# A change to a kernel

A Trainium2 kernel in Tile for eight cores. Each change is traced through the code before it is run; then its result is given, and at the end why.

## The inputs

From the reference program:

~~~python
kernel_name = 'mk_adj_preln_d2_adj_r2_f35004'
~~~

The reference program's inputs, by name, type and shape, before any split over the cores:

~~~text
x: bfloat16 [128, 64, 384]
adj: bfloat16 [128, 64, 64]
L0_gnn_Wl: bfloat16 [2, 384, 384]
L0_gnn_bl: bfloat16 [2, 384]
L0_gnn_Ws: bfloat16 [2, 384, 384]
L0_gnn_bs: bfloat16 [2, 384]
L0_gnn_Wr: bfloat16 [2, 384, 384]
L0_gnn_br: bfloat16 [2, 384]
L0_gnn_ln_w: bfloat16 [2, 384]
L0_gnn_ln_b: bfloat16 [2, 384]
L1_gnn_W_left: bfloat16 [384, 384]
L1_gnn_b_left: bfloat16 [384]
L1_gnn_W_self: bfloat16 [384, 384]
L1_gnn_b_self: bfloat16 [384]
L1_gnn_W_right: bfloat16 [384, 384]
L1_gnn_b_right: bfloat16 [384]
L1_gnn_gamma: bfloat16 [384]
L1_gnn_beta: bfloat16 [384]
~~~

## The kernel

This version passes the check below.

~~~python
import concourse.bass as bass
import concourse.tile as tile
from concourse import mybir
from concourse.kernels.custom_comms.operand import get_peer_info
from concourse.libnrt import PhysicalAddress
from concourse.replica_groups import logical_to_physical_core_id
F32 = mybir.dt.float32
BF16 = mybir.dt.bfloat16
ALU = mybir.AluOpType
ACTF = mybir.ActivationFunctionType
AX = mybir.AxisListType
ENG = mybir.EngineType
P = 128
D = 384
S = 64
NT = 8
GT = 2
NG = NT // GT
DE = D + 2
HW = 392
DS = D // 8
SCALE = float(1.0 / (384.0 ** 0.5))
EA, EB = 1.0073184967041016e-05, 1.6808509826660156e-05
def input_shard_spec():
    c = ("core_a", "core_b", "hbm")
    return {
        "x": (c, None, None),
        "adj": (c, None, None),
        "L1_gnn_W_left": (None, c),
        "L1_gnn_W_self": (None, c),
        "L1_gnn_W_right": (None, c),
    }
def bidx(l, k):
    return k * 2 + l if l < 2 else 6 + k
def kernel(tc, ins, outs):
    nc = tc.nc
    x, adj, out = ins["x"], ins["adj"], outs[0]
    w0src = [ins["L0_gnn_Wl"], ins["L0_gnn_Ws"], ins["L0_gnn_Wr"]]
    w2src = [ins["L1_gnn_W_left"], ins["L1_gnn_W_self"], ins["L1_gnn_W_right"]]
    pid = nc.sync.partition_id()
    with (
        tc.sbuf_pool(name="const", bufs=1) as cst,
        tc.sbuf_pool(name="work", bufs=2) as wk,
        tc.psum_pool(name="pproj", bufs=3) as pproj,
        tc.psum_pool(name="pctx", bufs=1) as pctx,
        tc.psum_pool(name="pu", bufs=1) as pu,
        tc.psum_pool(name="ptr", bufs=2) as ptr,
    ):
        xv = x[:].flatten_outer_dims().rearrange("(t p) d -> p t d", p=P)
        x0 = cst.tile([P, GT, D], BF16, name="x0")
        xr = cst.tile([P, NT - GT, D], BF16, name="xr")
        xt = [x0] + [xr[:, GT * (g - 1) : GT * g, :] for g in range(1, NG)]
        nc.sync.dma_start(out=x0[:], in_=xv[:, 0:GT, :])
        wn = {}
        def load_w(k):
            w_ = cst.tile([P, 3, D], BF16, name=f"wn{k}")
            nc.sync.dma_start(out=w_[:], in_=w0src[k][0].rearrange("(c p) d -> p c d", p=P))
            wn[k] = w_
        wsl = cst.tile([P, 2, 3, 3, DS], BF16, name="wsl")
        def load_rows(t_, r, src):
            nc.sync.dma_start(out=t_[r : r + src.shape[0], :], in_=src)
        adjn = cst.tile([S, 16, S], BF16, name="adjn")
        ident = cst.tile([P, P], BF16, name="ident")
        tri = cst.tile([P, 3, S], BF16, name="tri")
        bA = cst.tile([P, D], BF16, name="bA")
        bB = cst.tile([P, D], BF16, name="bB")
        nc.vector.memset(ident[:], 1.0)
        nc.vector.memset(tri[:], 1.0)
        nc.vector.memset(bA[:], 0.0)
        nc.vector.memset(bB[:], 0.0)
        load_w(1)
        load_w(0)
        for r, nm in ((0, "L0_gnn_bl"), (2, "L0_gnn_bs"), (4, "L0_gnn_br")):
            load_rows(bA, r, ins[nm][:, :])
        load_w(2)
        nc.sync.dma_start(out=adjn[:], in_=adj.rearrange("g i j -> i g j"))
        nc.sync.dma_start(out=xr[:], in_=xv[:, GT:NT, :])
        for k in (1, 0, 2):
            nc.sync.dma_start(
                out=wsl[:, 0, k], in_=w0src[k][1, :, bass.ds(pid * DS, DS)].rearrange("(c p) d -> p c d", p=P)
            )
        for k in (1, 0, 2):
            nc.sync.dma_start(out=wsl[:, 1, k], in_=w2src[k][:, :].rearrange("(c p) d -> p c d", p=P))
        for r, nm in ((3, "L0_gnn_ln_w"), (5, "L0_gnn_ln_b")):
            load_rows(bB, r, ins[nm][:, :])
        for r, nm in ((0, "L1_gnn_b_left"), (1, "L1_gnn_b_self"), (2, "L1_gnn_b_right")):
            load_rows(bB, r, ins[nm][:].unsqueeze(0))
        gbc = {}
        for nm, src in (
            ("g1", ins["L0_gnn_ln_w"][1]),
            ("b1", ins["L0_gnn_ln_b"][1]),
            ("g2", ins["L1_gnn_gamma"][:]),
            ("b2", ins["L1_gnn_beta"][:]),
        ):
            t_ = cst.tile([P, D], BF16, name=f"bc_{nm}")
            nc.sync.dma_start(out=t_[:], in_=src.partition_broadcast(P))
            gbc[nm] = t_
        every = [cst.tile([P, 8, GT * D], BF16, name=f"every{g}") for g in range(NG)]
        mine = [cst.tile([P, GT, D], BF16, name=f"mine{g}") for g in range(NG)]
        x2p = [cst.tile([P, GT, D], BF16, name=f"x2p{g}") for g in range(NG)]
        istk = cst.tile([P, S], BF16, name="istk")
        bdneg = cst.tile([P, P], BF16, name="bdneg")
        epsz = cst.tile([P, 2], BF16, name="epsz")
        mean1 = cst.tile([P, 1], BF16, name="mean1")
        nhalf = cst.tile([P, GT], F32, name="nhalf")
        H = [cst.tile([P, GT, 3, HW], BF16, name=f"H{i}") for i in range(2)]
        adjp = cst.tile([S, NG, 2, 2, S], BF16, name="adjp")
        wT = [cst.tile([P, 3, 3, D], BF16, name=f"wT{l}") for l in range(3)]
        wsh = [cst.tile([DS, 3, D], BF16, name=f"wsh{l}") for l in range(2)]
        bbc = {l: cst.tile([P, 3, D], BF16, name=f"bb{l}") for l in range(3)}
        bAc = cst.tile([P, D], BF16, name="bAc")
        bBc = cst.tile([P, D], BF16, name="bBc")
        gf = cst.tile([P, 3, 8], F32, name="gf")
        M3 = {a: [cst.tile([P, GT, 3, S], BF16, name=f"M3{a}{g}") for g in range(NG)] for a in "NP"}
        aT = {a: cst.tile([P, NT, S], BF16, name=f"aT{a}") for a in "NP"}
        def consts_first():
            nc.vector.memset(mean1[:], 1.0)
            nc.vector.memset(nhalf[:], -0.5)
            nc.gpsimd.affine_select(
                out=ident[:], in_=ident[:], pattern=[[-1, P]], compare_op=ALU.is_equal,
                fill=0.0, base=0, channel_multiplier=1,
            )
            for h in range(2):
                sl = slice(h * S, (h + 1) * S)
                nc.gpsimd.affine_select(
                    out=tri[sl, 0, :], in_=tri[sl, 0, :], pattern=[[-1, S]], compare_op=ALU.is_gt,
                    fill=0.0, base=0, channel_multiplier=1,
                )
                nc.gpsimd.affine_select(
                    out=tri[sl, 2, :], in_=tri[sl, 2, :], pattern=[[1, S]], compare_op=ALU.is_gt,
                    fill=0.0, base=0, channel_multiplier=-1,
                )
            nc.vector.memset(bdneg[:], 0.0)
            for h in range(2):
                sl = slice(h * S, (h + 1) * S)
                nc.vector.memset(bdneg[sl, sl], -1.0)
            nc.vector.memset(epsz[:, 0:1], 1e-10 * EA)
            nc.vector.memset(epsz[:, 1:2], 1e-10 * EB)
            for h_ in H:
                nc.vector.memset(h_[:, :, :, D : D + 1], EA)
                nc.vector.memset(h_[:, :, :, D + 1 : D + 2], EB)
            nc.vector.tensor_tensor(out=istk[:], in0=ident[:, 0:S], in1=ident[:, S:P], op=ALU.add)
            nc.vector.tensor_copy(tri[:, 1, :], istk[:])
        def rstd_of(v, n):
            r = wk.tile([P, n], F32, tag="rstd", bufs=4, name="rstd")
            nc.gpsimd.tensor_tensor(out=r[:], in0=v, in1=nhalf[:, 0:n], op=ALU.pow)
            return r
        nrm = {}
        done = set()
        def ln_chain(key, src, at=0, on_dve=False):
            d = {}
            def stats(t):
                if t == 0:
                    d["st"] = wk.tile([P, GT, 6], F32, tag="bnst", bufs=3, name="bnst")
                    d["mv"] = wk.tile([P, GT, 2], F32, tag="mv", bufs=4, name="mv")
                nc.vector.bn_stats(out=d["st"][:, t, :], in_=src[:, t, :])
            def finish():
                for t in range(GT):
                    nc.vector.bn_aggr(out=d["mv"][:, t, :], in_=d["st"][:, t, :])
                v = wk.tile([P, GT], F32, tag="v", bufs=3, name="v")
                nc.vector.tensor_scalar(out=v[:], in0=d["mv"][:, :, 1], scalar1=1e-5, scalar2=None, op0=ALU.add)
                d["r"] = rstd_of(v[:], GT)
                d["nm"] = wk.tile([P, GT], F32, tag="nm", bufs=3, name="nm")
                nrm[key] = wk.tile([P, GT, D], BF16, tag="nrm", bufs=6, name="nrm")
            def norm_dve():
                for t in range(GT):
                    nc.vector.tensor_scalar(
                        out=nrm[key][:, t, :], in0=src[:, t, :], scalar1=d["mv"][:, t, 0:1], scalar2=d["r"][:, t : t + 1],
                        op0=ALU.subtract, op1=ALU.mult,
                    )
                done.add(key)
            def shift():
                nc.vector.scalar_tensor_tensor(
                    out=d["nm"][:], in0=d["mv"][:, :, 0], scalar=-1.0, in1=d["r"][:], op0=ALU.mult, op1=ALU.mult
                )
            def norm_act():
                for t in range(GT):
                    nc.scalar.activation(
                        out=nrm[key][:, t, :], in_=src[:, t, :], func=ACTF.Identity,
                        scale=d["r"][:, t : t + 1], bias=d["nm"][:, t : t + 1],
                    )
                done.add(key)
            head = [("V", at, 0.47, lambda: stats(0)), ("V", at, 0.47, lambda: stats(1)), ("V", at, 0.25, finish)]
            if on_dve:
                return head + [("V", at, 0.6, norm_dve)]
            return head + [("V", at, 0.07, shift), ("A", at, 0.83, norm_act)]
        def transpose_relu(n_, affine):
            hT = wk.tile([P, GT, 3, P], BF16, tag="hT", bufs=3, name="hT")
            for t in range(GT):
                tp = ptr.tile([P, 3, P], BF16, tag="tr", name="tr")
                for c in range(3):
                    nc.tensor.transpose(tp[:, c, :], n_[:, t, c::3], ident[:])
                if affine:
                    for c in range(3):
                        nc.scalar.activation(
                            out=hT[:, t, c, :], in_=tp[:, c], func=ACTF.Relu, bias=gf[:, c, 5:6], scale=gf[:, c, 3:4],
                        )
                else:
                    nc.scalar.activation(out=hT[:, t], in_=tp[:], func=ACTF.Relu)
            return hT
        def prep_units(k, on_act):
            d = {}
            def mean():
                mps = ptr.tile([P, 3], F32, tag="tr", name="wmean")
                for c in range(3):
                    for e in range(3):
                        nc.tensor.matmul(
                            mps[:, c : c + 1], lhsT=wn[k][:, e, c::3], rhs=mean1[:],
                            start=(c == 0 and e == 0), stop=(e == 2), skip_group_check=True,
                        )
                d["m"] = wk.tile([P, 3], F32, tag="wms", bufs=3, name="wms")
                if on_act:
                    nc.scalar.mul(d["m"][:], mps[:], -1.0 / D)
                else:
                    nc.vector.tensor_scalar(out=d["m"][:], in0=mps[:], scalar1=-1.0 / D, scalar2=None, op0=ALU.mult)
            def unit(c):
                if c == 0:
                    mean()
                tp = ptr.tile([P, D], BF16, tag="tr", name="wtr")
                for e in range(3):
                    nc.tensor.transpose(tp[:, e * P : (e + 1) * P], wn[k][:, e, c::3], ident[:])
                m_ = d["m"][:, c : c + 1]
                if on_act:
                    nc.scalar.activation(out=wT[0][:, c, k, :], in_=tp[:], func=ACTF.Identity, bias=m_)
                else:
                    nc.vector.tensor_scalar(out=wT[0][:, c, k, :], in0=tp[:], scalar1=m_, scalar2=None, op0=ALU.add)
            return [lambda c=c: unit(c) for c in range(3)]
        def prep_share(l):
            mps = ptr.tile([DS, 3], F32, tag="tr", name="smean")
            for k in range(3):
                for e in range(3):
                    nc.tensor.matmul(
                        mps[:, k : k + 1], lhsT=wsl[:, l, k, e, :], rhs=mean1[:],
                        start=(k == 0 and e == 0), stop=(e == 2), skip_group_check=True,
                    )
            m_ = wk.tile([DS, 3], F32, tag="wms", bufs=3, name="sms")
            nc.vector.tensor_scalar(out=m_[:], in0=mps[:], scalar1=-1.0 / D, scalar2=None, op0=ALU.mult)
            for k in range(3):
                tp = ptr.tile([DS, D], BF16, tag="tr", name="str")
                for e in range(3):
                    nc.tensor.transpose(tp[:, e * P : (e + 1) * P], wsl[:, l, k, e, :], ident[:])
                nc.vector.tensor_scalar(out=wsh[l][:, k, :], in0=tp[:], scalar1=m_[:, k : k + 1], scalar2=None, op0=ALU.add)
        def share(l):
            inc = cc.remote_dma_broadcast_einops(
                wT[l + 1][:].rearrange("p c k e -> p c (k e)"), wsh[l][:].rearrange("p k e -> p (k e)"),
                remote_sem=cc.sems[NG + l], repeat="R (j c) f -> S (R j) c f", sizes={"c": 3},
            )
            cc.wait_inc(cc.sems[NG + l], inc, acquire=[wT[l + 1][:]])
        def centre_b(src, dst):
            st = wk.tile([P, 6], F32, tag="b9st", name="b9st")
            mv = wk.tile([P, 2], F32, tag="b9mv", name="b9mv")
            nc.vector.bn_stats(out=st[:], in_=src[:])
            nc.vector.bn_aggr(out=mv[:], in_=st[:])
            nc.vector.tensor_scalar(out=dst[:], in0=src[:], scalar1=mv[:, 0:1], scalar2=None, op0=ALU.subtract)
        def prep_gf():
            tp = ptr.tile([P, 3, 8], BF16, tag="tr", name="gtr")
            for c in range(3):
                nc.tensor.transpose(tp[:, c, 0:7], bB[0:7, c::3], ident[0:7, 0:7])
            nc.vector.tensor_copy(gf[:, :, 0:7], tp[:, :, 0:7])
        def prep_b(l, k):
            ps = pproj.tile([P, D], F32, tag="proj", name="bps")
            src, r = (bAc, k * 2 + l) if l < 2 else (bBc, k)
            nc.tensor.matmul(ps[:], lhsT=ident[:, r : r + 1].to_broadcast([P, P]), rhs=src[:], start=True, stop=True)
            nc.scalar.copy(out=bbc[l][:, k, :], in_=ps[:])
        def prep_adjT(arr):
            if arr == "P":
                av = adjn[:].rearrange("p (g h t) j -> p h g t j", h=2, t=2)
                for h in range(2):
                    nc.gpsimd.tensor_copy(adjp[:, :, :, h, :], av[:, h])
            tp = ptr.tile([P, NT, S], BF16, tag="tr", name="adjT")
            for g in range(NG):
                for t in range(GT):
                    b = 4 * g
                    if arr == "N":
                        src = adjn[:, b + 2 * t : b + 2 * t + 2, :].rearrange("p a j -> p (a j)")
                    else:
                        src = adjp[:, g, t].rearrange("p a j -> p (a j)")
                    nc.tensor.transpose(tp[:, g * GT + t, :], src, ident[0:S, 0:S])
            nc.scalar.copy(out=aT[arr][:], in_=tp[:])
        def mask_piece(arr, g):
            for t in range(GT):
                nc.vector.tensor_tensor(
                    out=M3[arr][g][:, t], in0=aT[arr][:, g * GT + t, :].unsqueeze(1).to_broadcast([P, 3, S]), in1=tri[:], op=ALU.mult
                )
        def scores(hT):
            u = pu.tile([P, GT, S], F32, tag="u", name="u")
            for t in range(GT):
                for c in range(3):
                    for h in range(2):
                        cols = hT[:, t, c, h * S : (h + 1) * S]
                        nc.tensor.matmul(
                            u[h * S : (h + 1) * S, t, :], lhsT=cols, rhs=cols,
                            start=(t == 0 and c == 0), stop=False, skip_group_check=True,
                        )
            m = wk.tile([P, GT], F32, tag="m", name="m")
            nc.vector.tensor_reduce(out=m[:], in_=u[:], axis=AX.X, op=ALU.max)
            dm = wk.tile([P, GT, S], BF16, tag="dm", name="dm")
            nc.vector.tensor_tensor(
                out=dm[:], in0=istk[:].unsqueeze(1).to_broadcast([P, GT, S]),
                in1=m[:].unsqueeze(2).to_broadcast([P, GT, S]), op=ALU.mult,
            )
            return u, dm
        def project(l, k, t, hT):
            ps = pproj.tile([P, D], F32, tag="proj", name="proj")
            for c in range(3):
                nc.tensor.matmul(
                    ps[:], lhsT=hT[:, t, c, :], rhs=wT[l][:, c, k, :],
                    start=(c == 0), stop=(c == 2),
                )
            return ps
        def evac(ps, l, k, t, Ht):
            nc.vector.tensor_tensor(out=Ht[:, t, k, 0:D], in0=ps[:], in1=bbc[l][:, k, :], op=ALU.add)
        def context(E, AM, Ht):
            cx = pctx.tile([P, GT, 512], F32, tag="cx", name="cx")
            for k in (0, 1, 2):
                for h in range(2):
                    for t in range(GT):
                        nc.tensor.matmul(
                            cx[t * S : (t + 1) * S, h, 0:DE],
                            lhsT=AM[h * S : (h + 1) * S, t, k, :], rhs=Ht[h * S : (h + 1) * S, t, k, 0:DE],
                            start=(k == 0), stop=(k == 2), skip_group_check=True,
                        )
                if k == 0:
                    for h in range(2):
                        for t in range(GT):
                            nc.tensor.matmul(
                                cx[t * S : (t + 1) * S, h, D:DE],
                                lhsT=E[h * S : (h + 1) * S, t, :], rhs=epsz[h * S : (h + 1) * S, :],
                                start=False, stop=False, skip_group_check=True,
                            )
            return cx
        def moments(cx):
            v = wk.tile([P, GT], F32, tag="ssq", name="ssq")
            for t in range(GT):
                junk = wk.tile([P, DE], BF16, tag="junk", name="junk")
                nc.scalar.activation(
                    out=junk[:], in_=cx[:, t, 0:DE], func=ACTF.Square, scale=SCALE, accum_out=v[:, t : t + 1]
                )
            return rstd_of(v[:], GT)
        def normalise(cx, r):
            n_ = wk.tile([P, GT, D], BF16, tag="nrm", bufs=6, name="nrm")
            for t in range(GT):
                nc.scalar.activation(out=n_[:, t, :], in_=cx[:, t, 0:D], func=ACTF.Copy, scale=r[:, t : t + 1])
            return n_
        def affine(n_, y2, gn, bn):
            y = wk.tile([P, GT, D], BF16, tag="y", bufs=3, name="y")
            nc.vector.tensor_tensor(out=y[:], in0=n_[:], in1=gbc[gn][:].unsqueeze(1).to_broadcast([P, GT, D]), op=ALU.mult)
            for t in range(GT):
                nc.gpsimd.tensor_tensor(out=y2[:, t, :], in0=y[:, t, :], in1=gbc[bn][:], op=ALU.add)
        def residual(y2, x2, pg):
            nc.vector.tensor_tensor(out=x2[:], in0=y2[:], in1=xt[pg][:], op=ALU.add)
            for t in range(GT):
                for h in range(2):
                    nc.sync.dma_start(out=x2p[pg][t * S : (t + 1) * S, h, :], in_=x2[h * S : (h + 1) * S, t, :])
        def relu_add(y2, res, out_t, t):
            nc.vector.scalar_tensor_tensor(
                out=out_t[:, t, :], in0=y2[:, t, :], scalar=0.0, in1=res[:, t, :], op0=ALU.max, op1=ALU.add
            )
        def phys(arm, logical):
            return PhysicalAddress.from_phys(logical_to_physical_core_id(logical, arm.node_id_4), node_id=arm.node_id_4)
        def route(arm, src, dst):
            return get_peer_info(phys(arm, src), phys(arm, dst))
        ov = out.rearrange("(r g h k) s d -> g h s r k d", r=8, g=NG, h=2, k=2)
        steps = [(0, 0), (0, 1), (0, 2), (1, 0), (0, 3), (1, 1), (1, 2), (1, 3), (2, 0), (2, 1), (2, 2), (2, 3)]
        ARR = ("N", "P", "N")
        with (
            tc.collective(
                replica_groups=[list(range(8))], shared_outs=[e[:] for e in every] + [wT[1][:], wT[2][:]], sems=NG + 2
            ) as cc,
            tc.manual_schedule(engines={ENG.PE, ENG.Activation, ENG.DVE, ENG.Pool}),
        ):
            def send(g):
                for arm in tc.SwitchCoreId([ENG.Pool], n=512):
                    rank = arm.logical % 8
                    root = arm.logical - rank
                    if rank == 0:
                        cc.wait_entry_barrier(synchronizes=[every[g][:]])
                        total = 0
                        for r in range(1, 8):
                            total += bin(route(arm, root + r, root).peer_dma_mask).count("1")
                        cc.wait_inc(cc.sems[g], total, acquire=[every[g][:]])
                    else:
                        to = route(arm, arm.logical, root)
                        cc.remote_dma(
                            every[g][:, rank, :], mine[g][:].rearrange("p t d -> p (t d)"), remote_sem=cc.sems[g],
                            pid=to.peer_pid, routing_id=to.peer_routing_id, dma_engine_mask=to.peer_dma_mask,
                        )
                with tc.If(pid == 0):
                    for h in range(2):
                        sl = slice(h * S, (h + 1) * S)
                        for k in range(2):
                            nc.sync.dma_start(out=ov[g, h, :, 0:1, k, :], in_=mine[g][sl, k, :].unsqueeze(1))
                            nc.sync.dma_start(
                                out=ov[g, h, :, 1:8, k, :],
                                in_=every[g][sl].rearrange("p r (k d) -> p r k d", k=2)[:, 1:8, k, :],
                            )
            chains = []
            def drain(eng, budget, now):
                for ch in chains:
                    while ch and ch[0][0] == eng and ch[0][1] <= now and ch[0][2] <= budget + 0.06:
                        budget -= ch[0][2]
                        ch.pop(0)[3]()
                chains[:] = [ch for ch in chains if ch]
                return budget
            def finish_chain(key):
                while key not in done:
                    for ch in chains:
                        if ch[-1][3] is keyed[key]:
                            ch.pop(0)[3]()
                            break
                    chains[:] = [ch for ch in chains if ch]
            keyed = {}
            def add_ln(key, src, pre=(), at=0, on_dve=False):
                ch = list(pre) + ln_chain(key, src, at, on_dve)
                keyed[key] = ch[-1][3]
                chains.append(ch)
            consts_first()
            for p_ in ln_chain((0, 0), x0, 0, True):
                p_[3]()
            for f in prep_units(1, True):
                f()
            hT = transpose_relu(nrm[0, 0], False)
            for f in prep_units(0, False):
                f()
            centre_b(bA, bAc)
            u, dm = scores(hT)
            for k in (1, 0, 2):
                prep_b(0, k)
            prep_adjT("N")
            mask_piece("N", 0)
            units = prep_units(2, True)
            for g in range(1, NG):
                add_ln((0, g), xt[g], on_dve=(g == 1))
            chains.append([("V", 0, 0.34, lambda g=g: mask_piece("N", g)) for g in (1, 2, 3)])
            late = {
                0: [lambda: prep_share(0), lambda: share(0), lambda: prep_adjT("P")],
                1: [lambda: prep_share(1), lambda: share(1), prep_gf],
                2: [lambda: centre_b(bB, bBc)] + [lambda k=k: prep_b(1, k) for k in range(3)],
                4: [lambda k=k: prep_b(2, k) for k in range(3)],
            }
            post = None
            def one_unit():
                if units:
                    units.pop(0)()
            for s, (l, g) in enumerate(steps):
                Ht = H[s % 2]
                last = s + 1 == len(steps)
                if s == 1:
                    chains.append([("V", 0, 0.34, lambda g=g: mask_piece("P", g)) for g in range(NG)])
                ps10 = project(l, 1, 0, hT)
                ps11 = project(l, 1, 1, hT)
                if post:
                    pl, pg, pcx = post
                    r = moments(pcx)
                drain("V", 1.5, s)
                nc.scalar.copy(out=Ht[:, 0, 1, 0:D], in_=ps10[:])
                nc.tensor.matmul(
                    u[:].rearrange("p t i -> p (t i)"), lhsT=bdneg[:], rhs=dm[:].rearrange("p t i -> p (t i)"),
                    start=False, stop=True, skip_group_check=True,
                )
                E = wk.tile([P, GT, S], BF16, tag="E", name="E")
                nc.scalar.activation(out=E[:], in_=u[:], func=ACTF.Exp, scale=SCALE)
                nc.scalar.copy(out=Ht[:, 1, 1, 0:D], in_=ps11[:])
                AM = wk.tile([P, GT, 3, S], BF16, tag="AM", name="AM")
                for t in range(GT):
                    nc.vector.tensor_tensor(
                        out=AM[:, t], in0=E[:, t, :].unsqueeze(1).to_broadcast([P, 3, S]), in1=M3[ARR[l]][g][:, t], op=ALU.mult
                    )
                for t in range(GT):
                    nc.gpsimd.tensor_tensor(out=Ht[:, t, 1, 0:D], in0=Ht[:, t, 1, 0:D], in1=bbc[l][:, 1, :], op=ALU.add)
                for t in range(GT):
                    ps = project(l, 0, t, hT)
                    evac(ps, l, 0, t, Ht)
                    one_unit()
                if post:
                    n_ = normalise(pcx, r)
                    if pl == 0:
                        nrm[1, pg] = n_
                        done.add((1, pg))
                    else:
                        y2 = wk.tile([P, GT, D], BF16, tag="y2", bufs=3, name="y2")
                        first = ("V", s, 0.47, lambda n_=n_, y2=y2, pl=pl: affine(n_, y2, "g%d" % pl, "b%d" % pl))
                        if pl == 1:
                            x2 = wk.tile([P, GT, D], BF16, tag="x2", bufs=3, name="x2")
                            add_ln(
                                (2, pg), x2,
                                [
                                    first,
                                    ("A", s + 1, 0.73, lambda y2=y2: nc.scalar.activation(out=y2[:], in_=y2[:], func=ACTF.Relu)),
                                    ("V", s + 1, 0.47, lambda y2=y2, x2=x2, pg=pg: residual(y2, x2, pg)),
                                ],
                                s + 1,
                            )
                        else:
                            chains.insert(0, [
                                first,
                                ("V", s + 1, 0.47, lambda y2=y2, pg=pg: relu_add(y2, x2p[pg], mine[pg], 0)),
                                ("V", s + 1, 0.47, lambda y2=y2, pg=pg: (relu_add(y2, x2p[pg], mine[pg], 1), send(pg))),
                            ])
                if s == 0:
                    one_unit()
                drain("V", 0.7, s)
                drain("A", 1.6, s)
                for t in range(GT):
                    ps = project(l, 2, t, hT)
                    evac(ps, l, 2, t, Ht)
                if not last:
                    key = steps[s + 1]
                    finish_chain(key)
                    hTn = transpose_relu(nrm[key], key[0] == 1)
                drain("V", 0.5, s)
                for f in late.get(s, []):
                    f()
                cx = context(E, AM, Ht)
                if not last:
                    u, dm = scores(hTn)
                    hT = hTn
                post = (l, g, cx)
            for ch in chains:
                for p_ in ch:
                    p_[3]()
            pl, pg, pcx = post
            r = moments(pcx)
            n_ = normalise(pcx, r)
            y2 = wk.tile([P, GT, D], BF16, tag="y2", bufs=3, name="y2")
            affine(n_, y2, "g2", "b2")
            for t in range(GT):
                relu_add(y2, x2p[pg], mine[pg], t)
            send(pg)
~~~

## The check

Each version is built for the chip and then run in the instruction-level simulator with its race detector on. The run must end, and the outputs must be finite and agree with the reference within bounds. A version can fail by a data race, a semaphore race, a deadlock, NaN or inf, wrong values, a read of memory that it has not written, or a refusal by the build. The simulator fills memory that was never written with NaN and refuses most reads of bytes that still belong to an earlier tile. Tile gives a tile its slot at its first write; tiles of one tag take their slots in the order in which the code first writes them, while other ready work may be reordered; a deadlock over slots is found when the kernel is built. The race detector takes semaphore waits and drains, with what follows from them, as order. Queue order serves between TensorE's matmuls and transposes, except in the row-tile case below; on another engine it does not order a compute instruction's write after an earlier compute instruction's read, whatever the distance. It also counts as data races, when nothing orders them, two engines on one PSUM bank and 32-partition quadrant, reads included; two matmuls from different row tiles of one tiling mode into one bank and quadrant; and two Pool instructions in which different Q7 cores both read or both write the same 16 partitions, the cores being counted from each operand's start partition. A wait on an engine's compute instruction covers its earlier compute instructions. Most reads of SBUF or PSUM bytes last written under another tensor's name are refused, padding included.

## Change 1, to the kernel above

~~~diff
--- before.py
+++ after.py
@@ -19,6 +19,7 @@
 DE = D + 2
 HW = 392
 DS = D // 8
+WARM = 7
 SCALE = float(1.0 / (384.0 ** 0.5))
 EA, EB = 1.0073184967041016e-05, 1.6808509826660156e-05
 def input_shard_spec():
@@ -64,6 +65,8 @@
         tri = cst.tile([P, 3, S], BF16, name="tri")
         bA = cst.tile([P, D], BF16, name="bA")
         bB = cst.tile([P, D], BF16, name="bB")
+        wz = cst.tile([P, 512], BF16, name="wz")
+        nc.vector.memset(wz[:], 0.0)
         nc.vector.memset(ident[:], 1.0)
         nc.vector.memset(tri[:], 1.0)
         nc.vector.memset(bA[:], 0.0)
@@ -159,8 +162,13 @@
                     nc.vector.bn_aggr(out=d["mv"][:, t, :], in_=d["st"][:, t, :])
                 v = wk.tile([P, GT], F32, tag="v", bufs=3, name="v")
                 nc.vector.tensor_scalar(out=v[:], in0=d["mv"][:, :, 1], scalar1=1e-5, scalar2=None, op0=ALU.add)
+                if not on_dve:
+                    d["neg"] = wk.tile([P, GT], F32, tag="neg", bufs=3, name="neg")
+                    nc.vector.tensor_scalar(out=d["neg"][:], in0=d["mv"][:, :, 0], scalar1=-1.0, scalar2=None, op0=ALU.mult)
                 d["r"] = rstd_of(v[:], GT)
-                d["nm"] = wk.tile([P, GT], F32, tag="nm", bufs=3, name="nm")
+                if not on_dve:
+                    d["nm"] = wk.tile([P, GT], F32, tag="nm", bufs=3, name="nm")
+                    nc.gpsimd.tensor_tensor(out=d["nm"][:], in0=d["neg"][:], in1=d["r"][:], op=ALU.mult)
                 nrm[key] = wk.tile([P, GT, D], BF16, tag="nrm", bufs=6, name="nrm")
             def norm_dve():
                 for t in range(GT):
@@ -169,10 +177,6 @@
                         op0=ALU.subtract, op1=ALU.mult,
                     )
                 done.add(key)
-            def shift():
-                nc.vector.scalar_tensor_tensor(
-                    out=d["nm"][:], in0=d["mv"][:, :, 0], scalar=-1.0, in1=d["r"][:], op0=ALU.mult, op1=ALU.mult
-                )
             def norm_act():
                 for t in range(GT):
                     nc.scalar.activation(
@@ -180,23 +184,27 @@
                         scale=d["r"][:, t : t + 1], bias=d["nm"][:, t : t + 1],
                     )
                 done.add(key)
-            head = [("V", at, 0.47, lambda: stats(0)), ("V", at, 0.47, lambda: stats(1)), ("V", at, 0.25, finish)]
+            head = [("V", at, 0.47, lambda: stats(0)), ("V", at, 0.47, lambda: stats(1)), ("V", at, 0.35, finish)]
             if on_dve:
                 return head + [("V", at, 0.6, norm_dve)]
-            return head + [("V", at, 0.07, shift), ("A", at, 0.83, norm_act)]
+            return head + [("A", at, 0.83, norm_act)]
         def transpose_relu(n_, affine):
             hT = wk.tile([P, GT, 3, P], BF16, tag="hT", bufs=3, name="hT")
+            if affine:
+                tp = ptr.tile([P, 3, GT, P], BF16, tag="tr", name="tr")
+                for c in range(3):
+                    for t in range(GT):
+                        nc.tensor.transpose(tp[:, c, t, :], n_[:, t, c::3], ident[:])
+                for c in range(3):
+                    nc.scalar.activation(
+                        out=hT[:, :, c, :], in_=tp[:, c], func=ACTF.Relu, bias=gf[:, c, 5:6], scale=gf[:, c, 3:4],
+                    )
+                return hT
             for t in range(GT):
                 tp = ptr.tile([P, 3, P], BF16, tag="tr", name="tr")
                 for c in range(3):
                     nc.tensor.transpose(tp[:, c, :], n_[:, t, c::3], ident[:])
-                if affine:
-                    for c in range(3):
-                        nc.scalar.activation(
-                            out=hT[:, t, c, :], in_=tp[:, c], func=ACTF.Relu, bias=gf[:, c, 5:6], scale=gf[:, c, 3:4],
-                        )
-                else:
-                    nc.scalar.activation(out=hT[:, t], in_=tp[:], func=ACTF.Relu)
+                nc.scalar.activation(out=hT[:, t], in_=tp[:], func=ACTF.Relu)
             return hT
         def prep_units(k, on_act):
             d = {}
@@ -263,10 +271,6 @@
             nc.tensor.matmul(ps[:], lhsT=ident[:, r : r + 1].to_broadcast([P, P]), rhs=src[:], start=True, stop=True)
             nc.scalar.copy(out=bbc[l][:, k, :], in_=ps[:])
         def prep_adjT(arr):
-            if arr == "P":
-                av = adjn[:].rearrange("p (g h t) j -> p h g t j", h=2, t=2)
-                for h in range(2):
-                    nc.gpsimd.tensor_copy(adjp[:, :, :, h, :], av[:, h])
             tp = ptr.tile([P, NT, S], BF16, tag="tr", name="adjT")
             for g in range(NG):
                 for t in range(GT):
@@ -278,14 +282,20 @@
                     nc.tensor.transpose(tp[:, g * GT + t, :], src, ident[0:S, 0:S])
             nc.scalar.copy(out=aT[arr][:], in_=tp[:])
         def mask_piece(arr, g):
+            if (arr, g) in done:
+                return
+            done.add((arr, g))
             for t in range(GT):
                 nc.vector.tensor_tensor(
                     out=M3[arr][g][:, t], in0=aT[arr][:, g * GT + t, :].unsqueeze(1).to_broadcast([P, 3, S]), in1=tri[:], op=ALU.mult
                 )
-        def scores(hT):
+        def scores(hT, chunked):
             u = pu.tile([P, GT, S], F32, tag="u", name="u")
-            for t in range(GT):
-                for c in range(3):
+            order = [(t, c) for t in range(GT) for c in range(3)]
+            if chunked:
+                order.sort(key=lambda tc_: tc_[1])
+            for t, c in order:
+                if True:
                     for h in range(2):
                         cols = hT[:, t, c, h * S : (h + 1) * S]
                         nc.tensor.matmul(
@@ -347,8 +357,7 @@
             nc.vector.tensor_tensor(out=y[:], in0=n_[:], in1=gbc[gn][:].unsqueeze(1).to_broadcast([P, GT, D]), op=ALU.mult)
             for t in range(GT):
                 nc.gpsimd.tensor_tensor(out=y2[:, t, :], in0=y[:, t, :], in1=gbc[bn][:], op=ALU.add)
-        def residual(y2, x2, pg):
-            nc.vector.tensor_tensor(out=x2[:], in0=y2[:], in1=xt[pg][:], op=ALU.add)
+        def permute(x2, pg):
             for t in range(GT):
                 for h in range(2):
                     nc.sync.dma_start(out=x2p[pg][t * S : (t + 1) * S, h, :], in_=x2[h * S : (h + 1) * S, t, :])
@@ -365,11 +374,14 @@
         ARR = ("N", "P", "N")
         with (
             tc.collective(
-                replica_groups=[list(range(8))], shared_outs=[e[:] for e in every] + [wT[1][:], wT[2][:]], sems=NG + 2
+                replica_groups=[list(range(8))], shared_outs=[e[:] for e in every] + [wT[1][:], wT[2][:]], sems=NG + 3
             ) as cc,
             tc.manual_schedule(engines={ENG.PE, ENG.Activation, ENG.DVE, ENG.Pool}),
         ):
-            def send(g):
+            def send(g, only=None):
+                ks = range(2) if only is None else (only,)
+                sem = cc.sems[g if only is None or only == 0 else NG + 2]
+                dst = every[g][:].rearrange("p r (k d) -> p r k d", k=2)
                 for arm in tc.SwitchCoreId([ENG.Pool], n=512):
                     rank = arm.logical % 8
                     root = arm.logical - rank
@@ -378,22 +390,19 @@
                         total = 0
                         for r in range(1, 8):
                             total += bin(route(arm, root + r, root).peer_dma_mask).count("1")
-                        cc.wait_inc(cc.sems[g], total, acquire=[every[g][:]])
+                        cc.wait_inc(sem, total, acquire=[dst[:, :, ks[0] : ks[-1] + 1, :]])
                     else:
                         to = route(arm, arm.logical, root)
                         cc.remote_dma(
-                            every[g][:, rank, :], mine[g][:].rearrange("p t d -> p (t d)"), remote_sem=cc.sems[g],
+                            dst[:, rank, ks[0] : ks[-1] + 1, :], mine[g][:, ks[0] : ks[-1] + 1, :], remote_sem=sem,
                             pid=to.peer_pid, routing_id=to.peer_routing_id, dma_engine_mask=to.peer_dma_mask,
                         )
                 with tc.If(pid == 0):
                     for h in range(2):
                         sl = slice(h * S, (h + 1) * S)
-                        for k in range(2):
+                        for k in ks:
                             nc.sync.dma_start(out=ov[g, h, :, 0:1, k, :], in_=mine[g][sl, k, :].unsqueeze(1))
-                            nc.sync.dma_start(
-                                out=ov[g, h, :, 1:8, k, :],
-                                in_=every[g][sl].rearrange("p r (k d) -> p r k d", k=2)[:, 1:8, k, :],
-                            )
+                            nc.sync.dma_start(out=ov[g, h, :, 1:8, k, :], in_=dst[sl, 1:8, k, :])
             chains = []
             def drain(eng, budget, now):
                 for ch in chains:
@@ -415,15 +424,21 @@
                 keyed[key] = ch[-1][3]
                 chains.append(ch)
             consts_first()
+            warm = pctx.tile([P, GT, 512], F32, tag="cx", name="warm")
+            for i in range(WARM):
+                nc.tensor.matmul(warm[:, 0, :], lhsT=wz[:, 0:P], rhs=wz[:], start=True, stop=True)
             for p_ in ln_chain((0, 0), x0, 0, True):
                 p_[3]()
             for f in prep_units(1, True):
                 f()
             hT = transpose_relu(nrm[0, 0], False)
+            centre_b(bA, bAc)
             for f in prep_units(0, False):
                 f()
-            centre_b(bA, bAc)
-            u, dm = scores(hT)
+            av = adjn[:].rearrange("p (g h t) j -> p h g t j", h=2, t=2)
+            for h in range(2):
+                nc.gpsimd.tensor_copy(adjp[:, :, :, h, :], av[:, h])
+            u, dm = scores(hT, False)
             for k in (1, 0, 2):
                 prep_b(0, k)
             prep_adjT("N")
@@ -461,6 +476,7 @@
                 E = wk.tile([P, GT, S], BF16, tag="E", name="E")
                 nc.scalar.activation(out=E[:], in_=u[:], func=ACTF.Exp, scale=SCALE)
                 nc.scalar.copy(out=Ht[:, 1, 1, 0:D], in_=ps11[:])
+                mask_piece(ARR[l], g)
                 AM = wk.tile([P, GT, 3, S], BF16, tag="AM", name="AM")
                 for t in range(GT):
                     nc.vector.tensor_tensor(
@@ -486,13 +502,13 @@
                                 (2, pg), x2,
                                 [
                                     first,
-                                    ("A", s + 1, 0.73, lambda y2=y2: nc.scalar.activation(out=y2[:], in_=y2[:], func=ACTF.Relu)),
-                                    ("V", s + 1, 0.47, lambda y2=y2, x2=x2, pg=pg: residual(y2, x2, pg)),
+                                    ("V", s + 1, 0.47, lambda y2=y2, pg=pg, x2=x2: relu_add(y2, xt[pg], x2, 0)),
+                                    ("V", s + 1, 0.47, lambda y2=y2, pg=pg, x2=x2: (relu_add(y2, xt[pg], x2, 1), permute(x2, pg))),
                                 ],
                                 s + 1,
                             )
                         else:
-                            chains.insert(0, [
+                            chains.append([
                                 first,
                                 ("V", s + 1, 0.47, lambda y2=y2, pg=pg: relu_add(y2, x2p[pg], mine[pg], 0)),
                                 ("V", s + 1, 0.47, lambda y2=y2, pg=pg: (relu_add(y2, x2p[pg], mine[pg], 1), send(pg))),
@@ -513,17 +529,29 @@
                     f()
                 cx = context(E, AM, Ht)
                 if not last:
-                    u, dm = scores(hTn)
+                    u, dm = scores(hTn, key[0] == 1)
                     hT = hTn
                 post = (l, g, cx)
             for ch in chains:
                 for p_ in ch:
                     p_[3]()
             pl, pg, pcx = post
-            r = moments(pcx)
-            n_ = normalise(pcx, r)
+            r = []
+            for t in range(GT):
+                v = wk.tile([P, 1], F32, tag="vl", bufs=2, name="vl")
+                junk = wk.tile([P, DE], BF16, tag="junk", name="junk")
+                nc.scalar.activation(out=junk[:], in_=pcx[:, t, 0:DE], func=ACTF.Square, scale=SCALE, accum_out=v[:])
+                r.append(rstd_of(v[:], 1))
             y2 = wk.tile([P, GT, D], BF16, tag="y2", bufs=3, name="y2")
-            affine(n_, y2, "g2", "b2")
-            for t in range(GT):
-                relu_add(y2, x2p[pg], mine[pg], t)
-            send(pg)
+            n_ = wk.tile([P, D], BF16, tag="nl", bufs=1, name="nl")
+            nc.scalar.activation(out=n_[:], in_=pcx[:, 1, 0:D], func=ACTF.Copy, scale=r[1][:])
+            nc.vector.scalar_tensor_tensor(
+                out=y2[:, 0, :], in0=pcx[:, 0, 0:D], scalar=r[0][:], in1=gbc["g2"][:], op0=ALU.mult, op1=ALU.mult
+            )
+            nc.vector.tensor_tensor(out=y2[:, 0, :], in0=y2[:, 0, :], in1=gbc["b2"][:], op=ALU.add)
+            relu_add(y2, x2p[pg], mine[pg], 0)
+            send(pg, 0)
+            nc.vector.tensor_tensor(out=y2[:, 1, :], in0=n_[:], in1=gbc["g2"][:], op=ALU.mult)
+            nc.vector.tensor_tensor(out=y2[:, 1, :], in0=y2[:, 1, :], in1=gbc["b2"][:], op=ALU.add)
+            relu_add(y2, x2p[pg], mine[pg], 1)
+            send(pg, 1)
~~~

### Trace

1. The hunks, in order.
- `WARM = 7`; a new const tile `wz` [128,512] BF16, zeroed by DVE.
- `finish` gains `neg` (DVE, tag neg, bufs 3) and moves `nm` to Pool. `shift` goes; the cost of `finish` becomes 0.35.
- `transpose_relu` with `affine`: one `tr` tile [P,3,GT,P] and three activations.
- `prep_adjT` loses the `adjp` copies, which move before the first `scores`.
- `mask_piece` is guarded by `done` and is also called in each step.
- `scores(hT, chunked)` reorders the matmuls.
- `residual` becomes two `relu_add` calls plus `permute`; the ACT relu goes.
- `sems=NG + 3`; `send(g, only)` may send one half k.
- Seven warm matmuls go into tag cx; `centre_b(bA, bAc)` moves earlier.
- Layer 2 chains are appended, not inserted in front.
- The tail is split per t, with tags vl and nl and two sends.

2. Warm matmuls. `nc.tensor.matmul(warm[:, 0, :], lhsT=wz[:, 0:P], rhs=wz[:], start=True, stop=True)` reads bytes set by `nc.vector.memset(wz[:], 0.0)`. The output is 512 fp32 columns, exactly one 2 KiB bank, the limit in the Trainium skill's PSUM page. `pctx` has one slot of two banks, and pproj 3, pu 1 and ptr 2 make eight with it, as before. Can stale bits or the slot hurt `context`? Only PE touches `warm`, so the slot passes to the first `cx` behind PE work. The `context` matmuls with k==0 have `start=True`, which clears the bits per bank and quadrant. Closed.

3. `neg` and `nm`. For a chain not on DVE, `neg` = -mean is written by DVE, `r` by a Pool pow, then Pool writes `nm` = neg*r, all F32 in SBUF and starting at partition 0. Each Q7 core therefore reads its own 16 partitions, and Tile adds the waits. The value equals the old (-1*mean)*r. Chains on DVE use neither tile, and `norm_dve` does not read `nm`.
Can the slots lock, since `nm` is now held from `finish` to `norm_act`? The users are (0,2), (0,3), then (2,0) to (2,3). `finish_chain` forces (0,2) by the end of s=1 and (0,3) by s=3. The chains (2,0), (2,1), (2,2), (2,3) are added at s=4, 6, 7, 8 with `at` one later, and are forced done at s=7, 8, 9, 10. The (2,3) statistics start at s=9, when (2,0) and (2,1) are done, so at most three are live against bufs=3. Tag rstd has four slots: at most three chain results plus one `moments` result. Closed.

4. Transposes. The `tr` tile is 3*2*128*2 = 1536 bytes, in one bank. Six transposes write [P,128] BF16 blocks at even, aligned offsets. `tp[:, c]` is [P,2,128], and `out=hT[:, :, c, :]` is [P,2,128] with a row step of 384. Columns 5 and 3 of `gf` are written by `prep_gf` in late[1], and the first affine key (1,0) comes at the end of s=2. Closed.

5. `scores`. With chunked, a stable sort gives (0,0),(1,0),(0,1),(1,1),(0,2),(1,2). `start` is set only for t==0 and c==0, once for each h: partitions 0-63, then 64-127. Does (1,0) with `start=False` find clear bits? Its quadrants were cleared by (0,0) of the same h, and that matmul set only columns 0-63. Columns 64-127 are therefore clear and are overwritten. Later c add on. The caller passes `key[0] == 1` with `key` from the same step. Closed.

6. `adjp` and masks. The Pool copies read `adjn` after its DMA and write all h before `prep_adjT("P")` in late[0]; `av[:, h]` has the shape [64,4,2,64] on both sides. `done.add((arr, g))` uses a string first, so it cannot equal an integer key that `finish_chain` looks up. By s=3, `mask_piece("P", 0)` has found `aT["P"]` from late[0]. At s=8 `M3["N"]` exists already and the call returns. The mask now always precedes its AM multiply. Closed.

7. Residual. Before: relu(y2) on ACT, then + xt. Now `max(y2,0) + xt[pg][:, t, :]` per t, the same function. `xt[0]` is a tile and the others are slices of `xr`; both take [:, t, :]. `permute` runs in the lambda after t=1, so x2 is whole. For x2, (2,0) must finish by s=7 and (2,3) first writes at s=9 or later, so three slots do. Closed.

8. Appending the layer 2 chains. Can y2 (bufs=3) run short? At s=10 the live tiles are at most those of (2,3), pg0 and pg1; (2,3) ends by `finish_chain` there at the latest. At s=11 they are at most pg0, pg1 and pg2. The closing loop empties the chains in list order before the tail's y2. For SP, the (2,3) permutes come from a chain ahead of any send, and no peer waits for anything that rank 0 does inside `send`. The order of code is equal on all cores. Closed.

9. `send`. With only=None, `ks` is range(2), `ks[0]`=0 and `ks[-1]`=1. The remote slices are [P,2,384] on both sides, and the semaphore is `cc.sems[g]` as before. For g=3, k=0 uses sems[3] and k=1 uses sems[6]; `share` uses 4 and 5; seven exist. Can one half's increments meet the other half's wait? Each half has its own semaphore and one wait for the sum over seven senders. The k=0 acquire covers [:, :, 0:1, :], k=1 the rest, and each store reads only its k. A k=1 arrival while SP stores k=0 touches other bytes.
The second `cc.wait_entry_barrier(synchronizes=[every[g][:]])` names all of every[3] after the k=0 stores began. Its body is not printed. In the earlier sends peers may likewise write before rank 0 reaches this line, so it does not have to order their arrival. No failure follows from the printed lines.

10. Tail. `v` [P,1] comes from `accum_out`, then the pow with `nhalf[:, 0:1]`. DVE reads `pcx[:, 0, 0:D]` (bank 0) with scalar r[0], while ACT reads `pcx[:, 1, 0:D]` (bank 1). Could ACT still be reading bank 0? Its Square at t=0 produced v[0], hence r[0], so DVE starts after it. The DVE instruction has one PSUM tensor input, the SBUF inputs start at partition 0, and the output is BF16 in SBUF: legal. y2[:, 0] = cx*r*g2 + b2, and t=1 goes through `n_`, equal to the old normalise and affine apart from rounding. `relu_add` for t=1 writes mine[3][:, 1, :] while the k=0 send reads [:, 0:1, :]: disjoint. Rank 0's Pool blocks in the first send, but nothing on DVE for t=1 needs Pool. Closed.

11. Weighing. SBUF grows by about 2 KiB, far from the limit. No fault is certain on any schedule. The riskiest new access is the halved gather into every[3]; it is closed by `sem = cc.sems[g if only is None or only == 0 else NG + 2]` together with the per-k acquire. The leftover doubt is the repeated entry barrier and the three-dimensional remote operand, whose builders are unseen. The forecast is a pass.

Verdict before the run: it passes the check (chance of passing: 84 in 100).

### Result

The version passed the check.

## Why change 1 passed

A near version read memory that it had not written, or went out of bounds:

~~~text
concourse.bass_interp.WorkerFailure: Worker process crashed during simulation: 1 (exit code 1), 2 (exit code 1), 3 (exit code 1), 4 (exit code 1), 5 (exit code 1), 6 (exit code 1), 7 (exit code 1), 8 (exit code 1)
Worker 1 raised RuntimeError: Attempt to read data for sbuf tensor M3N1_191 (id: 54) accessed memory that's uninitialized
(The other workers' errors are in this exception's `raised`, and on stderr.)
~~~

From that version to this one:

~~~diff
--- before.py
+++ after.py
@@ -283,4 +283,7 @@
             nc.scalar.copy(out=aT[arr][:], in_=tp[:])
         def mask_piece(arr, g):
+            if (arr, g) in done:
+                return
+            done.add((arr, g))
             for t in range(GT):
                 nc.vector.tensor_tensor(
@@ -474,4 +477,5 @@
                 nc.scalar.activation(out=E[:], in_=u[:], func=ACTF.Exp, scale=SCALE)
                 nc.scalar.copy(out=Ht[:, 1, 1, 0:D], in_=ps11[:])
+                mask_piece(ARR[l], g)
                 AM = wk.tile([P, GT, 3, S], BF16, tag="AM", name="AM")
                 for t in range(GT):
~~~

The easiest place to break is the mask tile that a step's AM multiply reads. `M3["N"][1]` is filled by a chain that `drain` empties only while its budget allows, and no `finish_chain` covers that chain.

The change raises the cost of `finish` from 0.25 to 0.35. In the first drain of s=0 (1.5), chain (0,1) takes 0.47, 0.47 and 0.35 and leaves 0.21. A mask costs 0.34, above 0.21 + 0.06. The kernel before kept 0.31, so 0.34 fitted under 0.37 and mask 1 was emitted.

The later drains do not reach it. At s=0, 0.7 goes to the 0.6 item and 0.5 to a 0.47 item. At s=1, 1.5 goes to 0.47, 0.35 and 0.47, leaving 0.21 again. AM at s=1 then reads `M3["N"][1]` with no writer, which is the near version's message, naming `M3N1_191`.

Here `mask_piece(ARR[l], g)` stands just before AM, so the writer precedes the reader whatever the budget did. The guard `if (arr, g) in done` makes the leftover chain item return instead of writing again. The deciding rule, that a read of unwritten memory is refused, comes from the check and the message; the emission order comes from the code.

On a chip. No chip run of this version is shown, and a pass in the simulator leaves that open.

The trace in hindsight. Step 6 decided it: "The mask now always precedes its AM multiply." It did not work out the budgets that make the line necessary, and step 11 ranked the halved gather as riskiest instead.

Step 10 is false in "Rank 0's Pool blocks in the first send": `cc.wait_inc` is called without `block_collective=True`, so it only declares the count and holds no engine. Rank 0's later accesses to the acquired half wait for it.

Step 9 leaned on the unprinted body of `cc.wait_entry_barrier`. The pass settles, in the simulator only, the repeated barrier and the three-dimensional remote operand.

To carry over. When a change alters the cost figures of a budgeted emission queue, replay the budget by hand for the first steps and check that every tile a step reads is written by a forced call, not only by an item the budget may skip.
